# Two relational graph convolution layers followed by slice attention, with residuals

A Trainium2 kernel in raw Bass, and a series of changes to it. Each change is traced through the code, then its result is given.

The kernel normalises 20 tiles of up to 128 nodes, multiplies each by eight relation weights on TensorE, and splits every product into three bf16 parts held in `parts`, which DMAs store to `msg1` and `msg2`. GpSimd gathers the source rows of each edge step into a 16-slot `ring`, and TensorE sums them per destination tile in bank `agg` by matmuls with `onehot`, closing a tile whenever the step number equals the value loaded from `ends`. When a tile closes, layer 0 transforms it for the second convolution, and layer 1 normalises it and adds its product with its slice weights to banks `t0` and `t1`. A tail computes attention between the slices, and an output loop multiplies the stored slice weights by `mix`, alternating banks `c0` and `c1` and the two slots of `res`. Each engine runs its own instruction stream, and counting semaphores order the streams.

## The inputs

The reference program's inputs, by name, type and shape:

~~~text
x: float32 [2500, 256]
src: int32 [40000]
dst: int32 [40000]
edge_type_8: int32 [40000]
L0_gnn_W1: float32 [8, 256, 256]
L0_gnn_self_w1: float32 [256, 256]
L0_gnn_b1: float32 [256]
L0_gnn_W2: float32 [8, 256, 256]
L0_gnn_self_w2: float32 [256, 256]
L0_gnn_b2: float32 [256]
L0_ffn_W_fx: float32 [256, 512]
L0_ffn_b_fx: float32 [512]
L0_ffn_W_x: float32 [256, 512]
L0_ffn_b_x: float32 [512]
L0_ffn_W_slice: float32 [64, 64]
L0_ffn_b_slice: float32 [64]
L0_ffn_W_q: float32 [64, 64]
L0_ffn_W_k: float32 [64, 64]
L0_ffn_W_v: float32 [64, 64]
L0_ffn_W_out: float32 [512, 256]
L0_ffn_b_out: float32 [256]
L0_ffn_temperature: float32 [1, 8, 1, 1]
~~~

## The kernel

This version passes the check below.

~~~python
import concourse.bass as bass
from concourse import mybir
from contextlib import ExitStack
import numpy as np
f32 = mybir.dt.float32
bf16 = mybir.dt.bfloat16
i32 = mybir.dt.int32
u32 = mybir.dt.uint32
ALU = mybir.AluOpType
ACT = mybir.ActivationFunctionType
AX = mybir.AxisListType
P = 128
N, E, D, R = 2500, 40000, 256, 8
K2 = D // P
NT = -(-N // P)
TAIL = N - (NT - 1) * P
ET = -(-E // P)
EC = -(-ET // P)
RING = 16
HALF = RING // 2
STEPS = -(-(ET + NT - 1) // RING) * RING
GROUPS = STEPS // RING
ROW = 3 * D
CH = 4
CW = R * D // CH
H, C, G = 8, 64, 64
HP = H // 2
HG = H * G
EPS_LN = 1e-5
EPS_SLICE = 1e-5
SCALE = float(C) ** -0.5
NO_NODE = 4096
class Chain:
    def __init__(self, eng, sem, it=0, per_turn=0):
        self.eng, self.sem, self.base, self.n = eng, sem, it * per_turn, 0
    def done(self, ins):
        self.n += 1
        ins.then_inc(self.sem, 1)
        self.eng.wait_ge(self.sem, self.base + self.n)
def rgcn_slice_attention(nc, x, src, dst, rel, W1, self_w1, b1, W2, self_w2, b2, W_fx, b_fx, W_x, b_x,
                         W_slice, b_slice, W_q, W_k, W_v, W_out, b_out, temperature, out):
    msg1 = nc.dram_tensor("msg1", (NT * P * R, ROW), bf16, kind="Internal").ap()
    msg2 = nc.dram_tensor("msg2", (NT * P * R, ROW), bf16, kind="Internal").ap()
    msg_tiles = [m.rearrange("(t p r) d -> t p (r d)", p=P, r=R) for m in (msg1, msg2)]
    with ExitStack() as ctx:
        ctx.enter_context(nc.allow_non_contiguous_dma(reason="a few small columns of biases and indices"))
        sb = lambda name, shape, dt=f32: ctx.enter_context(nc.sbuf_tensor(name, shape, dt))
        sem = lambda name: ctx.enter_context(nc.semaphore(name))
        onehot = sb("onehot", [P, STEPS, P], bf16)
        ring = sb("ring", [P, RING, ROW], bf16)
        base = sb("base", [P, NT, D])
        area = sb("area", [P, HP * NT * P])
        wrel = area[:, 0:K2 * R * D].rearrange("p (k m) -> p k m", k=K2)
        o = K2 * R * D
        parts = area[:, o:o + CH * 2 * ROW // 2].bitcast(bf16).rearrange("p (c r h d) -> p c r h d", c=CH, r=2, h=3)
        o += CH * 2 * ROW // 2
        resid = area[:, o:o + 2 * CW].rearrange("p (b m) -> p b m", b=2)
        swT = area[:, :].rearrange("p (a n) -> p a n", a=HP)
        idx = sb("idx", [P, STEPS], i32)
        idx_now = sb("idx_now", [P, RING], u32)
        seg = sb("seg", [P, STEPS])
        wself = sb("wself", [P, K2, D])
        wfx = sb("wfx", [P, K2, HG])
        wlog = sb("wlog", [P, K2, HG])
        wout = sb("wout", [P, HP, D])
        b1_bo = sb("b1_bo", [P, D])
        b2_all = sb("b2_all", [P, D])
        blog = sb("blog", [P, HG])
        xin = sb("xin", [P, 2, D])
        xn = sb("xn", [P, 2, D])
        xT = sb("xT", [P, 2, K2, P])
        logit = sb("logit", [P, HG])
        sw = sb("sw", [P, HG])
        swsum = sb("swsum", [P, HG])
        ident = sb("ident", [P, P])
        ones = sb("ones", [P, P])
        zeros = sb("zeros", [P, D], bf16)
        bd = {n: sb(f"bd_{n}", [P, P]) for n in ("s", "q", "k", "v")}
        bfx_col = sb("bfx_col", [P, HP])
        bx_col = sb("bx_col", [P, HP])
        ends = sb("ends", [1, P], i32)
        eps = sb("eps", [P, 1])
        mask = sb("mask", [P, NT])
        stats = sb("stats", [P, 6])
        mv = sb("mv", [P, 2, 2])
        std = sb("std", [P, 2, 1])
        rstd = sb("rstd", [P, 2, 1])
        hmax = sb("hmax", [P, H])
        hsum = sb("hsum", [P, H])
        ringf = ring[:, :, :].rearrange("p s d -> p (s d)").bitcast(f32)
        ringi = ring[:, :, :].rearrange("p s d -> p (s d)").bitcast(i32)
        at = [0]
        def cut(view, *dims):
            n = int(np.prod(dims))
            got = view[:, at[0]:at[0] + n]
            at[0] += n
            return got.rearrange("p (a b) -> p a b", a=dims[0]) if len(dims) == 2 else got
        src_t, dst_t, rel_t = (cut(ringi, EC, P) for _ in range(3))
        nxt_t, lo_i, hi_i = (cut(ringi, EC) for _ in range(3))
        tile_no = cut(ringf, EC)
        start_lo, start_hi = cut(ringf, EC), cut(ringf, EC)
        row_f, dst_f = cut(ringf, EC, P), cut(ringf, EC, P)
        ge_lo, ge_hi = cut(ringf, EC, STEPS), cut(ringf, EC, STEPS)
        step_no = cut(ringf, STEPS)
        nt_of = cut(ringf, STEPS)
        endc = cut(ringf, 1)
        part_no = cut(ringf, 1)
        assert at[0] <= RING * ROW // 2
        ohf = onehot[:, :, :].rearrange("p s n -> p (s n)").bitcast(f32)
        wx = ohf[:, 0:K2 * HG].rearrange("p (k m) -> p k m", k=K2)
        wxT = ohf[:, 1024:1024 + D]
        bx_all = ohf[:, 1536:1536 + P * HP].rearrange("p (a n) -> p a n", a=HP)
        temp_all = ohf[:, 2048:2048 + H]
        itemp = ohf[:, 2064:2064 + H]
        bsl = ohf[:, 2080:2080 + G]
        le = ohf[:, 2304:2304 + STEPS]
        node_no = sb("node_no", [P, P], bf16)
        at[0] = 0
        ttn = cut(ringf, K2, HG)
        rnorm = cut(ringf, HG)
        cnorm = cut(ringf, HG)
        tokC = cut(ringf, HP, G)
        qkvT = [cut(ringf, HP, G) for _ in range(3)]
        att = cut(ringf, HP, G)
        attT = cut(ringf, HP, P)
        vo = cut(ringf, H, D)
        amax, asum = cut(ringf, HP), cut(ringf, HP)
        assert at[0] <= RING * ROW // 2
        mix = onehot[:, 0:16, :].rearrange("p s n -> p (s n)").bitcast(f32).rearrange("p (a d) -> p a d", a=HP)
        swTile = onehot[:, 16:32, :].rearrange("p s n -> p (s n)").bitcast(f32).rearrange("p (b a n) -> p b a n", b=2, a=HP)
        res = onehot[:, 32:48, :].rearrange("p s n -> p (s n)").bitcast(f32)[:, 0:2 * D].rearrange("p (b d) -> p b d", b=2)
        bank = {n: ctx.enter_context(nc.psum_tensor(n, [P, 512], f32))
                for n in ("agg", "tr", "self", "c0", "c1", "t0", "t1", "misc")}
        agg, chunk = bank["agg"][:, 0:D], [bank["c0"], bank["c1"]]
        xin_full = [sem("xin_full0"), sem("xin_full1")]
        part_sent = [sem(f"part_sent{c}") for c in range(CH)]
        slot_full = [sem(f"slot_full{i}") for i in range(RING)]
        res_sent = [sem("res_sent0"), sem("res_sent1")]
        names = """pads_set consts_set ld_edges ld_small ld_w1 ld_w2 ld_bo dve_prep edges_ready step_mm endc_ready
        ends_mm ends_ready bx_ready wxT_mm wxT_saved wlog_mm wlog_saved onehot_ready
        var_ready std_ready xn_ready tr_done xT_ready self_free self_mm chunk_mm hi_ready res_ready mid_ready lo_ready
        idx_copied rows_ready ring_free agg_done agg_free base_ready
        logit_mm logit_ready exp_ready sw_ready swT_done swT_saved
        norm1_steps norm2_steps base_steps slice_steps swsum_steps tail_steps
        norm_mm ttn_ready tok_mm tok_ready qkv_mm qkv_saved score_mm score_ready score_exp att_ready attT_mm attT_saved
        vo_mm vo_saved mix_mm mix_saved tile_copied out_mm out_added out_ready""".split()
        sems = {name: sem(name) for name in names}
        (pads_set, consts_set, ld_edges, ld_small, ld_w1, ld_w2, ld_bo, dve_prep, edges_ready, step_mm, endc_ready,
         ends_mm, ends_ready, bx_ready, wxT_mm, wxT_saved, wlog_mm, wlog_saved, onehot_ready,
         var_ready, std_ready, xn_ready, tr_done, xT_ready, self_free, self_mm, chunk_mm, hi_ready, res_ready, mid_ready, lo_ready,
         idx_copied, rows_ready, ring_free, agg_done, agg_free, base_ready,
         logit_mm, logit_ready, exp_ready, sw_ready, swT_done, swT_saved,
         norm1_steps, norm2_steps, base_steps, slice_steps, swsum_steps, tail_steps,
         norm_mm, ttn_ready, tok_mm, tok_ready, qkv_mm, qkv_saved, score_mm, score_ready, score_exp, att_ready, attT_mm, attT_saved,
         vo_mm, vo_saved, mix_mm, mix_saved, tile_copied, out_mm, out_added, out_ready) = (sems[name] for name in names)
        VO_BANKS, MIX_BANKS = ("agg", "tr", "self", "c1"), ("t0", "t1")
        past = {e.engine: sem(f"past_{n}") for n, e in (("pool", nc.gpsimd), ("act", nc.scalar), ("dve", nc.vector))}
        def alone(eng):
            eng.sem_inc(past[eng.engine], 1)
        def tile_at(view, j):
            return view[:, bass.ds(j, 1), :].rearrange("p a n -> p (a n)")
        def heads(view):
            return view.rearrange("p (h g) -> p h g", g=G)
        block = ctx.enter_context(nc.Block())
        EDGE_LOADS, SMALL_LOADS = 4 * 3 + EC, 17
        @block.sync
        def _(sp):
            sp.wait_ge(pads_set, 1)
            whole = (E // P) * P
            for arr, t in ((dst, dst_t), (src, src_t), (rel, rel_t)):
                for c in range(EC):
                    lo, hi = c * P * P, min((c + 1) * P * P, whole)
                    sp.dma_start(t[0:(hi - lo) // P, c, :], arr[lo:hi].rearrange("(t e) -> t e", e=P)).then_inc(ld_edges, 16)
                r0 = whole // P - (EC - 1) * P
                sp.dma_start(t[r0:r0 + 1, EC - 1, 0:E - whole], arr[whole:E].rearrange("(t e) -> t e", t=1)).then_inc(ld_edges, 16)
            firsts = dst[P:E:P].rearrange("(t e) -> t e", e=1)
            for c in range(EC):
                m = min(P, ET - 1 - c * P)
                sp.dma_start(nxt_t[0:m, c:c + 1], firsts[c * P:c * P + m, :]).then_inc(ld_edges, 16)
            for par in range(2):
                sp.dma_start(xin[:, par, :], x[par * P:(par + 1) * P, :]).then_inc(xin_full[par], 16)
            for k in range(K2):
                sp.dma_start(wrel[:, k, :].rearrange("p (r m) -> p r m", r=R), W1[:, k * P:(k + 1) * P, :].rearrange("r p m -> p r m")).then_inc(ld_w1, 16)
            sp.dma_start(wself[:, :, :], self_w1.rearrange("(k p) m -> p k m", p=P)).then_inc(ld_w1, 16)
            def send_table(jj, full):
                for par in range(2):
                    j = jj * 2 + par
                    for c in range(CH):
                        sp.wait_ge(lo_ready, j * CH + c + 1)
                        sp.dma_start(msg_tiles[0][bass.ds(j, 1), :, c * 2 * ROW:(c + 1) * 2 * ROW].rearrange("a p d -> (a p) d"),
                                     parts[:, c, :, :, :].rearrange("p r h d -> p (r h d)")).then_inc(part_sent[c], 16)
                    if full:
                        sp.wait_ge(xn_ready, j + 1)
                    if par < full:
                        sp.dma_start(xin[:, par, :], x[bass.ds((j + 2) * P, P), :]).then_inc(xin_full[par], 16)
                    elif full:
                        sp.dma_start(xin[0:TAIL, par, :], x[N - TAIL:N, :]).then_inc(xin_full[par], 16)
            with sp.Fori(0, NT // 2 - 2) as jj:
                send_table(jj, 2)
            send_table(NT // 2 - 2, 1)
            send_table(NT // 2 - 1, 0)
            sp.wait_ge(chunk_mm, NT * CH)
            for k in range(K2):
                sp.dma_start(wrel[:, k, :].rearrange("p (r m) -> p r m", r=R), W2[:, k * P:(k + 1) * P, :].rearrange("r p m -> p r m")).then_inc(ld_w2, 16)
            sp.dma_start(wself[:, :, :], self_w2.rearrange("(k p) m -> p k m", p=P)).then_inc(ld_w2, 16)
            with sp.Fori(0, 2 * GROUPS) as g:
                for i in range(RING):
                    sp.wait_ge(slot_full[i], (g + 1) * 16)
                    sp.sem_inc(rows_ready, 1)
            with sp.Fori(0, NT // 2 - 1) as jj:
                for par in range(2):
                    sp.wait_ge(out_ready, jj * 2 + par + 1)
                    sp.dma_start(out[bass.ds((jj * 2 + par) * P, P), :], res[:, par, :]).then_inc(res_sent[par], 16)
            sp.wait_ge(out_ready, NT - 1)
            sp.dma_start(out[(NT - 2) * P:(NT - 1) * P, :], res[:, 0, :]).then_inc(res_sent[0], 16)
            sp.wait_ge(out_ready, NT)
            sp.dma_start(out[N - TAIL:N, :], res[0:TAIL, 1, :]).then_inc(res_sent[1], 16)
            for par in range(2):
                sp.wait_ge(res_sent[par], 16 * (NT // 2))
        @block.gpsimd
        def _(pool):
            nc.gpsimd.memset(dst_t, NO_NODE)
            nc.gpsimd.memset(src_t, 0)
            nc.gpsimd.memset(rel_t, 0)
            nc.gpsimd.memset(nxt_t, NO_NODE).then_inc(pads_set, 1)
            nc.gpsimd.memset(ones[:, :], 1.0)
            nc.gpsimd.memset(zeros[:, :], 0.0)
            nc.gpsimd.memset(swsum[:, :], 0.0)
            nc.gpsimd.memset(eps[:, :], EPS_LN)
            nc.gpsimd.memset(mask[:, :], 1.0)
            for m in bd.values():
                nc.gpsimd.memset(m[:, :], 0.0)
            nc.gpsimd.iota(tile_no, [[P, EC]], base=0, channel_multiplier=1, allow_small_or_imprecise_dtypes=True)
            nc.gpsimd.iota(step_no, [[1, STEPS]], base=0, channel_multiplier=0, allow_small_or_imprecise_dtypes=True)
            nc.gpsimd.iota(part_no, [[0, 1]], base=0, channel_multiplier=1, allow_small_or_imprecise_dtypes=True)
            nc.gpsimd.iota(node_no[:, :], [[1, P]], base=0, channel_multiplier=0, allow_small_or_imprecise_dtypes=True)
            nc.gpsimd.memset(ident[:, :], 0.0).then_inc(pads_set, 1)
            pool.wait_ge(pads_set, 2)
            nc.gpsimd.affine_select(out=ident[:, :], in_=ident[:, :], compare_op=ALU.not_equal, fill=1.0, base=0,
                                    pattern=[[-1, P]], channel_multiplier=1)
            last = mask[:, NT - 1:NT]
            nc.gpsimd.affine_select(out=last, in_=last, compare_op=ALU.is_gt, fill=0.0, base=TAIL,
                                    pattern=[[0, 1]], channel_multiplier=-1).then_inc(consts_set, 1)
            def gather(layer):
                with pool.Fori(0, GROUPS) as g:
                    for h in range(2):
                        pool.wait_ge(ring_free, (g + layer * GROUPS) * RING + (h + 1) * HALF)
                        nc.gpsimd.tensor_copy(idx_now[:, h * HALF:(h + 1) * HALF],
                                              idx[:, bass.ds(g * RING + h * HALF, HALF)]).then_inc(idx_copied, 1)
                        pool.wait_ge(idx_copied, (g + layer * GROUPS) * 2 + h + 1)
                        alone(pool)
                        for i in range(h * HALF, (h + 1) * HALF):
                            nc.gpsimd.indirect_dma_start(
                                ring[:, i, :], None, (msg1, msg2)[layer],
                                bass.IndirectOffsetOnAxis(ap=idx_now[:, i:i + 1], axis=0)).then_inc(slot_full[i], 16)
            for layer in range(2):
                for c in range(CH):
                    pool.wait_ge(part_sent[c], 16 * NT * (layer + 1))
                gather(layer)
        @block.scalar
        def _(act):
            n = 0
            act.wait_ge(consts_set, 1)
            for name, w in (("s", W_slice), ("q", W_q), ("k", W_k), ("v", W_v)):
                for h2 in range(2):
                    act.dma_start(bd[name][h2 * C:(h2 + 1) * C, h2 * C:(h2 + 1) * C], w).then_inc(ld_small, 16)
                    n += 1
            for t, a in ((b1_bo, b1), (b2_all, b2)):
                act.dma_start(t[:, :], a.rearrange("(a n) -> a n", a=1).to_broadcast([P, D])).then_inc(ld_small, 16)
                n += 1
            act.dma_start(bsl, b_slice.rearrange("(a n) -> a n", a=1).to_broadcast([P, G])).then_inc(ld_small, 16)
            act.dma_start(temp_all, temperature.rearrange("a h b c -> a (h b c)").to_broadcast([P, H])).then_inc(ld_small, 16)
            act.dma_start(bfx_col[:, :], b_fx.rearrange("(a p) -> p a", p=P)).then_inc(ld_small, 16)
            act.dma_start(bx_col[:, :], b_x.rearrange("(a p) -> p a", p=P)).then_inc(ld_small, 16)
            act.dma_start(wx, W_x.rearrange("(k p) m -> p k m", p=P)).then_inc(ld_small, 16)
            act.dma_start(wfx[:, :, :], W_fx.rearrange("(k p) m -> p k m", p=P)).then_inc(ld_small, 16)
            act.dma_start(wout[:, :, :], W_out.rearrange("(a p) m -> p a m", p=P)).then_inc(ld_small, 16)
            n += 7
            assert n == SMALL_LOADS
            for a in range(HP):
                act.wait_ge(wxT_mm, a + 1)
                if a:
                    act.wait_ge(wlog_mm, a)
                nc.scalar.copy(wxT, bank["tr"][:, 0:D]).then_inc(wxT_saved, 1)
            def split(tile, j, send):
                for c in range(CH):
                    if send:
                        act.wait_ge(part_sent[c], tile * 16)
                    elif c == 0:
                        with act.If(j > 0):
                            for cc in range(CH):
                                act.wait_ge(part_sent[cc], j * 16)
                            alone(act)
                    act.wait_ge(chunk_mm, tile * CH + c + 1)
                    p3 = parts[:, c, :, :, :]
                    nc.scalar.copy(p3[:, :, 0, :], chunk[c % 2][:, :].rearrange("p (r d) -> p r d", r=2)).then_inc(hi_ready, 1)
                    act.wait_ge(res_ready, tile * CH + c + 1 + 2)
                    nc.scalar.copy(p3[:, :, 1, :], resid[:, c % 2, :].rearrange("p (r d) -> p r d", r=2)).then_inc(mid_ready, 1)
                    if send:
                        act.wait_ge(lo_ready, tile * CH + c + 1)
                        act.dma_start(msg_tiles[1][bass.ds(j, 1), :, c * 2 * ROW:(c + 1) * 2 * ROW].rearrange("a p d -> (a p) d"),
                                      p3.rearrange("p r h d -> p (r h d)")).then_inc(part_sent[c], 16)
            with act.Fori(0, NT) as j:
                act.wait_ge(var_ready, j + 1)
                nc.scalar.activation(std[:, 0, :], mv[:, 0, 1:2], ACT.Sqrt, bias=eps[:, :], scale=1.0).then_inc(std_ready, 1)
                act.wait_ge(tr_done, j + 1)
                nc.scalar.copy(xT[:, 0, :, :].rearrange("p k n -> p (k n)"), bank["tr"][:, 0:D]).then_inc(xT_ready, 1)
                split(j, j, False)
            act.dma_start(xin[:, 0, :], x[0:P, :]).then_inc(xin_full[0], 16)
            def hidden(j):
                act.wait_ge(tr_done, j + NT + 1)
                nc.scalar.copy(xT[:, 0, :, :].rearrange("p k n -> p (k n)"), bank["tr"][:, 0:D]).then_inc(xT_ready, 1)
                split(j + NT, j, True)
                act.wait_ge(base_ready, j + 1)
            with act.Fori(0, NT - 2) as j:
                hidden(j)
                act.dma_start(xin[:, 0, :], x[bass.ds((j + 1) * P, P), :]).then_inc(xin_full[0], 16)
            hidden(NT - 2)
            act.dma_start(xin[0:TAIL, 0, :], x[N - TAIL:N, :]).then_inc(xin_full[0], 16)
            hidden(NT - 1)
            act.dma_start(b1_bo[:, :], b_out.rearrange("(a n) -> a n", a=1).to_broadcast([P, D])).then_inc(ld_bo, 16)
            act.sem_inc(swT_saved, 1)
            with act.Fori(0, NT) as j:
                act.wait_ge(var_ready, j + NT + 1)
                nc.scalar.activation(std[:, 0, :], mv[:, 0, 1:2], ACT.Sqrt, bias=eps[:, :], scale=1.0).then_inc(std_ready, 1)
                act.wait_ge(tr_done, j + 2 * NT + 1)
                nc.scalar.copy(xT[:, 0, :, :].rearrange("p k n -> p (k n)"), bank["tr"][:, 0:D]).then_inc(xT_ready, 1)
                act.wait_ge(logit_ready, j + 1)
                nc.scalar.activation(logit[:, :], logit[:, :], ACT.Exp).then_inc(exp_ready, 1)
                act.wait_ge(swT_done, j + 1)
                nc.scalar.copy(swT[:, :, bass.ds(j * P, P)], chunk[1][:, :].rearrange("p (a n) -> p a n", a=HP)).then_inc(swT_saved, 1)
            act.wait_ge(qkv_mm, 1)
            for n3, name in enumerate(("agg", "tr", "self")):
                nc.scalar.copy(qkvT[n3], bank[name][:, 0:HP * G].rearrange("p (a g) -> p a g", a=HP)).then_inc(qkv_saved, 1)
            act.wait_ge(score_ready, 1)
            nc.scalar.activation(att, att, ACT.Exp, scale=SCALE).then_inc(score_exp, 1)
            act.wait_ge(vo_mm, 1)
            for h2 in range(2):
                for half in range(2):
                    nc.scalar.copy(vo[0:G, 4 * half + h2:4 * half + h2 + 3:2, :],
                                   bank[VO_BANKS[2 * h2 + half]][0:G, :].rearrange("p (h d) -> p h d", h=2)).then_inc(vo_saved, 1)
            act.wait_ge(mix_mm, 1)
            for half, name in enumerate(MIX_BANKS):
                nc.scalar.copy(mix[:, 2 * half:2 * half + 2, :], bank[name][:, :].rearrange("p (a d) -> p a d", a=2)).then_inc(mix_saved, 1)
            with act.Fori(0, NT // 2) as jj:
                for par in range(2):
                    j = jj * 2 + par
                    act.wait_ge(out_mm, j + 1)
                    nc.scalar.copy(swTile[:, par, :, :], swT[:, :, bass.ds(j * P, P)]).then_inc(tile_copied, 1)
        @block.vector
        def _(dve):
            ch = Chain(dve, dve_prep)
            dve.wait_ge(ld_edges, 16 * EDGE_LOADS)
            dve.wait_ge(consts_set, 1)
            ch.done(nc.vector.tensor_scalar(out=lo_i, in0=dst_t[:, :, 0], scalar1=7, scalar2=None, op0=ALU.logical_shift_right))
            nc.vector.memset(lo_i[0:1, 0:1], 0)
            ch.done(nc.vector.tensor_scalar(out=hi_i, in0=nxt_t, scalar1=7, scalar2=None, op0=ALU.logical_shift_right))
            ch.done(nc.vector.tensor_tensor(out=start_lo, in0=lo_i, in1=tile_no, op=ALU.add))
            ch.done(nc.vector.scalar_tensor_tensor(out=start_hi, in0=hi_i, scalar=1.0, in1=tile_no, op0=ALU.add, op1=ALU.add))
            for c in range(EC):
                nc.vector.tensor_scalar(out=ge_lo[:, c, :], in0=step_no, scalar1=start_lo[:, c:c + 1], scalar2=None, op0=ALU.is_ge)
                ch.done(nc.vector.tensor_scalar(out=ge_hi[:, c, :], in0=step_no, scalar1=start_hi[:, c:c + 1], scalar2=None, op0=ALU.is_ge))
            nc.vector.tensor_tensor(out=ge_hi, in0=ge_lo, in1=ge_hi, op=ALU.subtract)
            nc.vector.scalar_tensor_tensor(out=row_f, in0=src_t, scalar=float(R), in1=rel_t, op0=ALU.mult, op1=ALU.add)
            nc.vector.tensor_copy(dst_f, dst_t).then_inc(edges_ready, 1)
            dve.wait_ge(step_mm, 1)
            ch.done(nc.vector.scalar_tensor_tensor(out=nt_of, in0=step_no, scalar=1.0, in1=bank["agg"][:, 0:STEPS], op0=ALU.add, op1=ALU.subtract))
            nc.vector.tensor_copy(idx[:, :], bank["self"][:, 0:STEPS])
            nc.vector.scalar_tensor_tensor(out=seg[:, :], in0=nt_of, scalar=-float(P), in1=bank["misc"][:, 0:STEPS],
                                           op0=ALU.mult, op1=ALU.add)
            ch.done(nc.vector.tensor_scalar(out=le, in0=nt_of, scalar1=part_no, scalar2=None, op0=ALU.is_le))
            nc.vector.tensor_reduce(out=endc, in_=le, axis=AX.X, op=ALU.add).then_inc(endc_ready, 1)
            dve.wait_ge(ends_mm, 1)
            ch.done(nc.vector.tensor_scalar(out=ends[:, :], in0=bank["tr"][0:1, 0:P], scalar1=-1.0, scalar2=None, op0=ALU.add))
            nc.vector.memset(ends[0:1, NT:], 1 << 20).then_inc(ends_ready, 1)
            dve.wait_ge(ld_small, 16 * SMALL_LOADS)
            ch.done(nc.vector.tensor_scalar(out=itemp, in0=temp_all, scalar1=0.1, scalar2=5.0, op0=ALU.max, op1=ALU.min))
            ch.done(nc.vector.reciprocal(itemp, itemp))
            nc.vector.tensor_copy(bx_all, bx_col[:, :].rearrange("p (a n) -> p a n", n=1).to_broadcast([P, HP, P])).then_inc(bx_ready, 1)
            for a in range(HP):
                dve.wait_ge(wlog_mm, a + 1)
                pair = slice(a * P, (a + 1) * P)
                two = itemp[:, 2 * a:2 * a + 2].rearrange("p (h g) -> p h g", g=1).to_broadcast([P, 2, G])
                for k in range(K2):
                    nc.vector.tensor_tensor(out=heads(wlog[:, k, pair]), in0=heads(chunk[0][:, k * P:(k + 1) * P]), in1=two, op=ALU.mult)
                ch.done(nc.vector.tensor_tensor(out=heads(blog[:, pair]), in0=heads(chunk[0][:, 2 * P:3 * P]),
                                        in1=bsl.rearrange("p (a g) -> p a g", a=1).to_broadcast([P, 2, G]), op=ALU.add))
                nc.vector.tensor_tensor(out=heads(blog[:, pair]), in0=heads(blog[:, pair]), in1=two, op=ALU.mult).then_inc(wlog_saved, 1)
            nc.vector.sem_inc(res_ready, 2)
            nc.vector.sem_inc(self_free, 1)
            dve.wait_ge(wlog_saved, HP)
            def norm(c, rows, n, par):
                alone(dve)
                c.done(nc.vector.bn_stats(stats[:, :], rows))
                alone(dve)
                ins = nc.vector.bn_aggr(mv[:, 0, :], stats[:, :])
                ins.then_inc(var_ready, 1)
                dve.wait_ge(std_ready, n + 1)
                c.done(nc.vector.reciprocal(rstd[:, 0, :], std[:, 0, :]))
                return nc.vector.tensor_scalar(out=xn[:, par, :], in0=rows, scalar1=mv[:, 0, 0:1], scalar2=rstd[:, 0, :],
                                               op0=ALU.subtract, op1=ALU.mult)
            def split(tile):
                for c in range(CH):
                    p3 = parts[:, c, :, :, :]
                    left = resid[:, c % 2, :].rearrange("p (r d) -> p r d", r=2)
                    dve.wait_ge(hi_ready, tile * CH + c + 1)
                    nc.vector.tensor_tensor(out=left, in0=chunk[c % 2][:, :].rearrange("p (r d) -> p r d", r=2),
                                            in1=p3[:, :, 0, :], op=ALU.subtract).then_inc(res_ready, 1)
                    dve.wait_ge(mid_ready, tile * CH + c + 1)
                    nc.vector.tensor_tensor(out=p3[:, :, 2, :], in0=left, in1=p3[:, :, 1, :], op=ALU.subtract).then_inc(lo_ready, 1)
            def one_hots(g):
                nc.vector.tensor_tensor(
                    out=onehot[:, bass.ds(g * RING, RING), :],
                    in0=node_no[:, :].rearrange("p (a n) -> p a n", a=1).to_broadcast([P, RING, P]),
                    in1=seg[:, bass.ds(g * RING, RING)].rearrange("p (s a) -> p s a", a=1).to_broadcast([P, RING, P]),
                    op=ALU.is_equal).then_inc(onehot_ready, 1)
            with dve.Fori(0, NT // 2) as jj:
                c = Chain(dve, norm1_steps, jj, 4)
                for par in range(2):
                    j = jj * 2 + par
                    dve.wait_ge(xin_full[par], (jj + 1) * 16)
                    norm(c, xin[:, par, :], j, par).then_inc(xn_ready, 1)
                    dve.wait_ge(self_mm, j + 1)
                    nc.vector.tensor_tensor(out=tile_at(base, j), in0=bank["self"][:, 0:D], in1=b1_bo[:, :], op=ALU.add).then_inc(self_free, 1)
                    split(j)
                    one_hots(j)
                assert c.n == 4
            for g in range(NT, GROUPS):
                one_hots(g)
            with dve.Fori(0, NT) as j:
                dve.wait_ge(agg_done, j + 1)
                nc.vector.tensor_tensor(out=xn[:, 0, :], in0=agg, in1=tile_at(base, j), op=ALU.add).then_inc(agg_free, 1)
                dve.wait_ge(agg_free, j + 1)
                nc.vector.tensor_scalar(out=xn[:, 0, :], in0=xn[:, 0, :], scalar1=0.0, scalar2=None, op0=ALU.max).then_inc(xn_ready, 1)
                dve.wait_ge(self_mm, j + NT + 1)
                dve.wait_ge(xin_full[0], (j + NT // 2 + 1) * 16)
                nc.vector.tensor_tensor(out=tile_at(base, j), in0=bank["self"][:, 0:D], in1=xin[:, 0, :], op=ALU.add).then_inc(self_free, 1)
                dve.wait_ge(self_free, j + NT + 2)
                nc.vector.tensor_tensor(out=tile_at(base, j), in0=tile_at(base, j), in1=b2_all[:, :], op=ALU.add).then_inc(base_ready, 1)
                split(j + NT)
            with dve.Fori(0, NT) as j:
                c = Chain(dve, slice_steps, j, 7)
                rows = tile_at(base, j)
                dve.wait_ge(agg_done, j + NT + 1)
                nc.vector.tensor_tensor(out=rows, in0=agg, in1=rows, op=ALU.add).then_inc(agg_free, 1)
                dve.wait_ge(agg_free, j + NT + 1)
                norm(c, rows, j + NT, 0).then_inc(xn_ready, 1)
                dve.wait_ge(logit_mm, j + 1)
                c.done(nc.vector.tensor_tensor(out=logit[:, :], in0=chunk[0][:, :], in1=blog[:, :], op=ALU.add))
                c.done(nc.vector.tensor_reduce(out=hmax[:, :], in_=heads(logit[:, :]), axis=AX.X, op=ALU.max))
                nc.vector.tensor_tensor(out=heads(logit[:, :]), in0=heads(logit[:, :]),
                                        in1=hmax[:, :].rearrange("p (h g) -> p h g", g=1).to_broadcast([P, H, G]),
                                        op=ALU.subtract).then_inc(logit_ready, 1)
                dve.wait_ge(exp_ready, j + 1)
                c.done(nc.vector.tensor_reduce(out=hsum[:, :], in_=heads(logit[:, :]), axis=AX.X, op=ALU.add))
                c.done(nc.vector.reciprocal(hsum[:, :], hsum[:, :]))
                c.done(nc.vector.tensor_scalar(out=hsum[:, :], in0=hsum[:, :], scalar1=mask[:, bass.ds(j, 1)], scalar2=None, op0=ALU.mult))
                nc.vector.tensor_tensor(out=heads(sw[:, :]), in0=heads(logit[:, :]),
                                        in1=hsum[:, :].rearrange("p (h g) -> p h g", g=1).to_broadcast([P, H, G]),
                                        op=ALU.mult).then_inc(sw_ready, 1)
                dve.wait_ge(sw_ready, j + 1)
                nc.vector.tensor_tensor(out=swsum[:, :], in0=swsum[:, :], in1=sw[:, :], op=ALU.add).then_inc(swsum_steps, 1)
                assert c.n == 7
            ch = Chain(dve, tail_steps)
            dve.wait_ge(norm_mm, 1)
            nrm = bank["misc"][:, :]
            ch.done(nc.vector.tensor_scalar(out=rnorm, in0=nrm, scalar1=EPS_SLICE, scalar2=None, op0=ALU.add))
            ch.done(nc.vector.reciprocal(rnorm, rnorm))
            for m in range(K2):
                nc.vector.tensor_tensor(out=ttn[:, m, :], in0=bank[f"t{m}"][:, :], in1=rnorm, op=ALU.mult).then_inc(ttn_ready, 1)
            ch.done(nc.vector.tensor_tensor(out=cnorm, in0=nrm, in1=rnorm, op=ALU.mult))
            for h2 in range(2):
                rows = slice(h2 * C, (h2 + 1) * C)
                ch.done(nc.vector.tensor_tensor(
                    out=tokC[rows, :, :], in0=cnorm[rows, :].rearrange("p (a n) -> p a n", a=HP)[:, :, h2 * G:(h2 + 1) * G],
                    in1=bfx_col[rows, :].rearrange("p (a n) -> p a n", n=1).to_broadcast([C, HP, G]), op=ALU.mult))
            dve.wait_ge(tok_mm, 1)
            for h2 in range(2):
                rows = slice(h2 * C, (h2 + 1) * C)
                nc.vector.tensor_tensor(
                    out=tokC[rows, :, :], in0=tokC[rows, :, :],
                    in1=bank["c0"][rows, :].rearrange("p (a n) -> p a n", a=HP)[:, :, h2 * G:(h2 + 1) * G],
                    op=ALU.add).then_inc(tok_ready, 1)
            dve.wait_ge(score_mm, 1)
            for h2 in range(2):
                rows = slice(h2 * G, (h2 + 1) * G)
                s3 = bank[f"t{h2}"][rows, 0:HP * G].rearrange("p (a g) -> p a g", a=HP)
                ch.done(nc.vector.tensor_reduce(out=amax[rows, :], in_=s3, axis=AX.X, op=ALU.max))
                ch.done(nc.vector.tensor_tensor(out=att[rows, :, :], in0=s3,
                                                in1=amax[rows, :].rearrange("p (a n) -> p a n", n=1).to_broadcast([G, HP, G]), op=ALU.subtract))
            nc.vector.sem_inc(score_ready, 1)
            dve.wait_ge(score_exp, 1)
            ch.done(nc.vector.tensor_reduce(out=asum, in_=att, axis=AX.X, op=ALU.add))
            ch.done(nc.vector.reciprocal(asum, asum))
            nc.vector.tensor_tensor(out=att, in0=att, in1=asum.rearrange("p (a n) -> p a n", n=1).to_broadcast([P, HP, G]),
                                    op=ALU.mult).then_inc(att_ready, 1)
            dve.wait_ge(attT_mm, 1)
            nc.vector.tensor_copy(attT[0:G, :, :], bank["misc"][0:G, :].rearrange("p (a n) -> p a n", a=HP)).then_inc(attT_saved, 1)
            dve.wait_ge(ld_bo, 16)
            nc.vector.sem_inc(out_added, 2)
            with dve.Fori(0, NT // 2) as jj:
                for par in range(2):
                    j = jj * 2 + par
                    with dve.If(jj > 0):
                        dve.wait_ge(res_sent[par], jj * 16)
                        alone(dve)
                    dve.wait_ge(out_mm, 2 + j + 1)
                    nc.vector.tensor_tensor(out=res[:, par, :], in0=bank[f"c{par}"][:, 0:D], in1=tile_at(base, j), op=ALU.add).then_inc(out_added, 1)
                    dve.wait_ge(out_added, j + 3)
                    nc.vector.tensor_tensor(out=res[:, par, :], in0=res[:, par, :], in1=b1_bo[:, :], op=ALU.add).then_inc(out_ready, 1)
        @block.tensor
        def _(pe):
            mm = nc.tensor.matmul
            pe.wait_ge(consts_set, 1)
            pe.wait_ge(edges_ready, 1)
            for lhsT, rhs, to in ((None, ge_lo, "agg"), (row_f, ge_hi, "self"), (dst_f, ge_hi, "misc")):
                for c in range(EC):
                    last = mm(bank[to][:, 0:STEPS], ones[:, :] if lhsT is None else lhsT[:, c, :], rhs[:, c, :],
                              start=(c == 0), stop=(c == EC - 1))
            last.then_inc(step_mm, 1)
            pe.wait_ge(endc_ready, 1)
            mm(bank["tr"][0:1, 0:P], endc, ident[:, :], start=True, stop=True).then_inc(ends_mm, 1)
            pe.wait_ge(ends_ready, 1)
            pe.wait_ge(bx_ready, 1)
            for a in range(HP):
                pair = slice(a * P, (a + 1) * P)
                if a:
                    pe.wait_ge(wxT_saved, a)
                for k in range(K2):
                    last = nc.tensor.transpose(bank["tr"][:, k * P:(k + 1) * P], wx[:, k, pair], ident[:, :])
                last.then_inc(wxT_mm, 1)
                pe.wait_ge(wxT_saved, a + 1)
                if a:
                    pe.wait_ge(wlog_saved, a)
                for k in range(K2):
                    mm(chunk[0][:, k * P:(k + 1) * P], wxT[:, k * P:(k + 1) * P], bd["s"][:, :], start=True, stop=True)
                mm(chunk[0][:, 2 * P:3 * P], bx_all[:, a, :], bd["s"][:, :], start=True, stop=True).then_inc(wlog_mm, 1)
            def transform(tile, par):
                pe.wait_ge(xn_ready, tile + 1)
                for k in range(K2):
                    last = nc.tensor.transpose(bank["tr"][:, k * P:(k + 1) * P], xn[:, par, k * P:(k + 1) * P], ident[:, :])
                last.then_inc(tr_done, 1)
                pe.wait_ge(xT_ready, tile + 1)
                pe.wait_ge(self_free, tile + 1)
                for k in range(K2):
                    last = mm(bank["self"][:, 0:D], xT[:, 0, k, :], wself[:, k, :], start=(k == 0), stop=(k == K2 - 1))
                last.then_inc(self_mm, 1)
                for c in range(CH):
                    pe.wait_ge(res_ready, tile * CH + c + 1)
                    for k in range(K2):
                        last = mm(chunk[c % 2][:, :], xT[:, 0, k, :], wrel[:, k, c * CW:(c + 1) * CW], start=(k == 0), stop=(k == K2 - 1))
                    last.then_inc(chunk_mm, 1)
            pe.wait_ge(wlog_saved, HP)
            pe.wait_ge(ld_w1, 16 * (K2 + 1))
            with pe.Fori(0, NT // 2) as jj:
                for par in range(2):
                    transform(jj * 2 + par, par)
            def clear(out):
                return mm(out, zeros[:, 0:P], zeros[:, :], start=True, stop=True, skip_group_check=True)
            def slices(t):
                pe.wait_ge(xn_ready, t + 2 * NT + 1)
                for k in range(K2):
                    last = nc.tensor.transpose(bank["tr"][:, k * P:(k + 1) * P], xn[:, 0, k * P:(k + 1) * P], ident[:, :])
                last.then_inc(tr_done, 1)
                pe.wait_ge(xT_ready, t + 2 * NT + 1)
                for k in range(K2):
                    last = mm(chunk[0][:, :], xT[:, 0, k, :], wlog[:, k, :], start=(k == 0), stop=(k == K2 - 1))
                last.then_inc(logit_mm, 1)
                pe.wait_ge(sw_ready, t + 1)
                for m in range(K2):
                    mm(bank[f"t{m}"][:, :], xn[:, 0, m * P:(m + 1) * P], sw[:, :], start=False, stop=True, skip_group_check=True)
                pe.wait_ge(swT_saved, t + 1)
                for a in range(HP):
                    last = nc.tensor.transpose(chunk[1][:, a * P:(a + 1) * P], sw[:, a * P:(a + 1) * P], ident[:, :])
                last.then_inc(swT_done, 1)
            tile = pe.alloc_register("tile")
            end = pe.alloc_register("end")
            pe.sem_inc(ring_free, RING)
            pe.wait_ge(onehot_ready, GROUPS)
            clear(agg)
            for layer in range(2):
                pe.reg_mov(tile, 0)
                pe.reg_mov(end, pe.value_load(ends[0:1, 0:1]))
                if layer:
                    pe.wait_ge(self_free, 2 * NT + 1)
                    for m in range(K2):
                        mm(bank[f"t{m}"][:, :], zeros[:, 0:P], onehot[:, 0:4, :].rearrange("p s n -> p (s n)"),
                           start=True, stop=True, skip_group_check=True)
                with pe.Fori(0, GROUPS) as g:
                    with pe.Fori(0, RING) as i:
                        s = g * RING + i
                        pe.wait_ge(rows_ready, s + layer * STEPS + 1)
                        for part in range(3):
                            last = mm(agg, onehot[:, bass.ds(s, 1), :].rearrange("p a n -> p (a n)"),
                                      ring[:, bass.ds(i, 1), part * D:(part + 1) * D].rearrange("p a n -> p (a n)"),
                                      start=False, stop=True, skip_group_check=True)
                        last.then_inc(ring_free, 1)
                        with pe.If(pe.snap(end) == s):
                            mm(agg, zeros[:, 0:P], zeros[:, :], start=False, stop=True, skip_group_check=True).then_inc(agg_done, 1)
                            t = pe.snap(tile, min_val=0, max_val=NT - 1)
                            pe.wait_ge(agg_free, t + layer * NT + 1)
                            clear(agg)
                            if layer == 0:
                                pe.wait_ge(ld_w2, 16 * (K2 + 1))
                                transform(t + NT, 0)
                            else:
                                slices(t)
                            pe.reg_add(tile, tile, 1)
                            t2 = pe.snap(tile, min_val=0, max_val=NT)
                            pe.reg_mov(end, pe.value_load(ends[0:1, bass.ds(t2, 1)]))
            pe.wait_ge(swsum_steps, NT)
            mm(bank["misc"][:, :], ones[:, :], swsum[:, :], start=True, stop=True).then_inc(norm_mm, 1)
            pe.wait_ge(ttn_ready, K2)
            for a in range(HP):
                pair = slice(a * P, (a + 1) * P)
                for k in range(K2):
                    last = mm(bank["c0"][:, pair], wfx[:, k, pair], ttn[:, k, pair], start=(k == 0), stop=(k == K2 - 1))
            last.then_inc(tok_mm, 1)
            pe.wait_ge(tok_ready, 2)
            tok = tokC.rearrange("p a g -> p (a g)")
            for name, to in (("q", "agg"), ("k", "tr"), ("v", "self")):
                last = mm(bank[to][:, 0:HP * G], bd[name][:, :], tok, start=True, stop=True)
            last.then_inc(qkv_mm, 1)
            pe.wait_ge(qkv_saved, 3)
            qT, kT, vT = qkvT
            for h2 in range(2):
                rows = slice(h2 * G, (h2 + 1) * G)
                for a in range(HP):
                    last = mm(bank[f"t{h2}"][rows, a * G:(a + 1) * G], qT[rows, a, :], kT[rows, a, :], start=True, stop=True)
            last.then_inc(score_mm, 1)
            for h2 in range(2):
                rows = slice(h2 * G, (h2 + 1) * G)
                for a in range(HP):
                    last = mm(bank[VO_BANKS[2 * h2 + a // 2]][0:G, (a % 2) * D:(a % 2 + 1) * D], vT[rows, a, :], wout[rows, a, :], start=True, stop=True)
            last.then_inc(vo_mm, 1)
            pe.wait_ge(att_ready, 1)
            for a in range(HP):
                last = nc.tensor.transpose(bank["misc"][0:G, a * P:(a + 1) * P], att[:, a, :], ident[:, :])
            last.then_inc(attT_mm, 1)
            pe.wait_ge(attT_saved, 1)
            pe.wait_ge(vo_saved, 4)
            for h2 in range(2):
                rows = slice(h2 * G, (h2 + 1) * G)
                for a in range(HP):
                    last = mm(bank[MIX_BANKS[a // 2]][rows, (a % 2) * D:(a % 2 + 1) * D], attT[0:G, a, rows], vo[0:G, 2 * a + h2, :], start=True, stop=True)
            last.then_inc(mix_mm, 1)
            pe.wait_ge(mix_saved, 2)
            pe.sem_inc(out_mm, 2)
            with pe.Fori(0, NT // 2) as jj:
                for par in range(2):
                    j = jj * 2 + par
                    pe.wait_ge(tile_copied, j + 1)
                    pe.wait_ge(out_added, j + 1)
                    for a in range(HP):
                        last = mm(bank[f"c{par}"][:, 0:D], swTile[:, par, a, :], mix[:, a, :], start=(a == 0), stop=(a == HP - 1))
                    last.then_inc(out_mm, 1)
_INS = ['x', 'src', 'dst', 'edge_type_8', 'L0_gnn_W1', 'L0_gnn_self_w1', 'L0_gnn_b1', 'L0_gnn_W2', 'L0_gnn_self_w2', 'L0_gnn_b2',
        'L0_ffn_W_fx', 'L0_ffn_b_fx', 'L0_ffn_W_x', 'L0_ffn_b_x', 'L0_ffn_W_slice', 'L0_ffn_b_slice', 'L0_ffn_W_q', 'L0_ffn_W_k',
        'L0_ffn_W_v', 'L0_ffn_W_out', 'L0_ffn_b_out', 'L0_ffn_temperature']
def kernel(**inputs):
    import concourse.bacc as bacc
    from concourse.bass_utils import run_bass_kernel_spmd
    nc = bacc.Bacc("TRN2", target_bir_lowering=False, num_devices=1)
    arrays, args = {}, []
    for name in _INS:
        a = np.ascontiguousarray(inputs[name])
        arrays[f"in_{name}"] = a
        args.append(nc.dram_tensor(f"in_{name}", a.shape, mybir.dt.from_np(a.dtype), kind="ExternalInput").ap())
    out = nc.dram_tensor("out", (N, D), f32, kind="ExternalOutput").ap()
    rgcn_slice_attention(nc, *args, out)
    r = run_bass_kernel_spmd(nc, [arrays], core_ids=[0])
    return r.results[0]["out"]
~~~

## The check

Each version is built for the chip and then run in the instruction-level simulator with its race detector on. The run must end, and the outputs must be finite and agree with the reference within bounds. A version can fail by a data race (a PSUM bank conflict among them), a semaphore race, a deadlock, NaN or inf, wrong values, a read of memory that it has not written, or a refusal by the build. The simulator fills memory that was never written with NaN and refuses most reads of bytes that still belong to an earlier tile.

## Change 1, to the kernel above

This one passes the check and is taken as given; a later change starts from it.

~~~diff
--- before.py
+++ after.py
@@ -154,9 +154,8 @@
          norm_mm, ttn_ready, tok_mm, tok_ready, qkv_mm, qkv_saved, score_mm, score_ready, score_exp, att_ready, attT_mm, attT_saved,
          vo_mm, vo_saved, mix_mm, mix_saved, tile_copied, out_mm, out_added, out_ready) = (sems[name] for name in names)
         VO_BANKS, MIX_BANKS = ("agg", "tr", "self", "c1"), ("t0", "t1")
-        past = {e.engine: sem(f"past_{n}") for n, e in (("pool", nc.gpsimd), ("act", nc.scalar), ("dve", nc.vector))}
         def alone(eng):
-            eng.sem_inc(past[eng.engine], 1)
+            eng.wait_ge(consts_set, 1)
         def tile_at(view, j):
             return view[:, bass.ds(j, 1), :].rearrange("p a n -> p (a n)")
         def heads(view):
~~~

## Change 2, on top of change 1

~~~diff
--- before.py
+++ after.py
@@ -154,8 +154,6 @@
          norm_mm, ttn_ready, tok_mm, tok_ready, qkv_mm, qkv_saved, score_mm, score_ready, score_exp, att_ready, attT_mm, attT_saved,
          vo_mm, vo_saved, mix_mm, mix_saved, tile_copied, out_mm, out_added, out_ready) = (sems[name] for name in names)
         VO_BANKS, MIX_BANKS = ("agg", "tr", "self", "c1"), ("t0", "t1")
-        def alone(eng):
-            eng.wait_ge(consts_set, 1)
         def tile_at(view, j):
             return view[:, bass.ds(j, 1), :].rearrange("p a n -> p (a n)")
         def heads(view):
@@ -247,7 +245,6 @@
                         nc.gpsimd.tensor_copy(idx_now[:, h * HALF:(h + 1) * HALF],
                                               idx[:, bass.ds(g * RING + h * HALF, HALF)]).then_inc(idx_copied, 1)
                         pool.wait_ge(idx_copied, (g + layer * GROUPS) * 2 + h + 1)
-                        alone(pool)
                         for i in range(h * HALF, (h + 1) * HALF):
                             nc.gpsimd.indirect_dma_start(
                                 ring[:, i, :], None, (msg1, msg2)[layer],
@@ -283,14 +280,14 @@
                 nc.scalar.copy(wxT, bank["tr"][:, 0:D]).then_inc(wxT_saved, 1)
             def split(tile, j, send):
                 for c in range(CH):
+                    act.wait_ge(chunk_mm, tile * CH + c + 1)
                     if send:
                         act.wait_ge(part_sent[c], tile * 16)
-                    elif c == 0:
-                        with act.If(j > 0):
-                            for cc in range(CH):
-                                act.wait_ge(part_sent[cc], j * 16)
-                            alone(act)
-                    act.wait_ge(chunk_mm, tile * CH + c + 1)
+                    elif send is None:
+                        if c == 0:
+                            with act.If(j > 0):
+                                for cc in range(CH):
+                                    act.wait_ge(part_sent[cc], j * 16)
                     p3 = parts[:, c, :, :, :]
                     nc.scalar.copy(p3[:, :, 0, :], chunk[c % 2][:, :].rearrange("p (r d) -> p r d", r=2)).then_inc(hi_ready, 1)
                     act.wait_ge(res_ready, tile * CH + c + 1 + 2)
@@ -304,7 +301,7 @@
                 nc.scalar.activation(std[:, 0, :], mv[:, 0, 1:2], ACT.Sqrt, bias=eps[:, :], scale=1.0).then_inc(std_ready, 1)
                 act.wait_ge(tr_done, j + 1)
                 nc.scalar.copy(xT[:, 0, :, :].rearrange("p k n -> p (k n)"), bank["tr"][:, 0:D]).then_inc(xT_ready, 1)
-                split(j, j, False)
+                split(j, j, None)
             act.dma_start(xin[:, 0, :], x[0:P, :]).then_inc(xin_full[0], 16)
             def hidden(j):
                 act.wait_ge(tr_done, j + NT + 1)
@@ -389,9 +386,7 @@
             nc.vector.sem_inc(self_free, 1)
             dve.wait_ge(wlog_saved, HP)
             def norm(c, rows, n, par):
-                alone(dve)
                 c.done(nc.vector.bn_stats(stats[:, :], rows))
-                alone(dve)
                 ins = nc.vector.bn_aggr(mv[:, 0, :], stats[:, :])
                 ins.then_inc(var_ready, 1)
                 dve.wait_ge(std_ready, n + 1)
@@ -500,10 +495,9 @@
             with dve.Fori(0, NT // 2) as jj:
                 for par in range(2):
                     j = jj * 2 + par
+                    dve.wait_ge(out_mm, 2 + j + 1)
                     with dve.If(jj > 0):
                         dve.wait_ge(res_sent[par], jj * 16)
-                        alone(dve)
-                    dve.wait_ge(out_mm, 2 + j + 1)
                     nc.vector.tensor_tensor(out=res[:, par, :], in0=bank[f"c{par}"][:, 0:D], in1=tile_at(base, j), op=ALU.add).then_inc(out_added, 1)
                     dve.wait_ge(out_added, j + 3)
                     nc.vector.tensor_tensor(out=res[:, par, :], in0=res[:, par, :], in1=b1_bo[:, :], op=ALU.add).then_inc(out_ready, 1)
@@ -574,6 +568,7 @@
                 last.then_inc(swT_done, 1)
             tile = pe.alloc_register("tile")
             end = pe.alloc_register("end")
+            pe.reg_mov(tile, 0)
             pe.sem_inc(ring_free, RING)
             pe.wait_ge(onehot_ready, GROUPS)
             clear(agg)
~~~

The helper `alone` and its calls go, some waits in ScalarE's `split` and in VectorE's output loop change order, and `tile` gets an additional `reg_mov`. Two things are to be checked: whether the `part_sent` and `res_sent` waits that now end their `If` bodies hold back the next writes of `parts` and `res`, and whether `bn_aggr` reads `stats` only after `bn_stats` has completed.

`split(j, j, None)` reaches the `elif send is None` branch, and at `c == 0` with `j > 0` it waits on all four `part_sent[cc]` for `j * 16`. SP adds 16 per chunk and tile, so this covers tiles 0 to `j - 1`. ScalarE must pass these waits before the copies that follow the `If`. In the second layer each chunk waits for `tile * 16`. Taking `chunk_mm` first closes no circle, because TensorE's matmuls for that chunk wait on `xT_ready`, `self_free` and `res_ready`, never on `part_sent`. On VectorE, `res_sent[par]` at `jj * 16` covers the slot's `jj` earlier stores and precedes the `tensor_tensor` that writes `res`.

`bn_stats` goes through `c.done`, which adds 1 to `norm1_steps` or `slice_steps` on completion and waits for `base + n`. The trips make 4 and 7 such steps, matching the asserts and `per_turn`, so `bn_aggr` starts only when `stats` is complete.

The additional `reg_mov` writes the same 0 that each layer's own `pe.reg_mov(tile, 0)` writes again.

Verdict: it passes the check.

Result: the version passed the check.

## Change 3, on top of change 2

~~~diff
--- before.py
+++ after.py
@@ -154,6 +154,9 @@
          norm_mm, ttn_ready, tok_mm, tok_ready, qkv_mm, qkv_saved, score_mm, score_ready, score_exp, att_ready, attT_mm, attT_saved,
          vo_mm, vo_saved, mix_mm, mix_saved, tile_copied, out_mm, out_added, out_ready) = (sems[name] for name in names)
         VO_BANKS, MIX_BANKS = ("agg", "tr", "self", "c1"), ("t0", "t1")
+        past = {e.engine: sem(f"past_{n}") for n, e in (("pool", nc.gpsimd), ("act", nc.scalar), ("dve", nc.vector))}
+        def alone(eng):
+            eng.sem_inc(past[eng.engine], 1)
         def tile_at(view, j):
             return view[:, bass.ds(j, 1), :].rearrange("p a n -> p (a n)")
         def heads(view):
@@ -301,7 +304,7 @@
                 nc.scalar.activation(std[:, 0, :], mv[:, 0, 1:2], ACT.Sqrt, bias=eps[:, :], scale=1.0).then_inc(std_ready, 1)
                 act.wait_ge(tr_done, j + 1)
                 nc.scalar.copy(xT[:, 0, :, :].rearrange("p k n -> p (k n)"), bank["tr"][:, 0:D]).then_inc(xT_ready, 1)
-                split(j, j, None)
+                split(j, j, False)
             act.dma_start(xin[:, 0, :], x[0:P, :]).then_inc(xin_full[0], 16)
             def hidden(j):
                 act.wait_ge(tr_done, j + NT + 1)
@@ -386,7 +389,9 @@
             nc.vector.sem_inc(self_free, 1)
             dve.wait_ge(wlog_saved, HP)
             def norm(c, rows, n, par):
+                alone(dve)
                 c.done(nc.vector.bn_stats(stats[:, :], rows))
+                alone(dve)
                 ins = nc.vector.bn_aggr(mv[:, 0, :], stats[:, :])
                 ins.then_inc(var_ready, 1)
                 dve.wait_ge(std_ready, n + 1)
@@ -495,9 +500,10 @@
             with dve.Fori(0, NT // 2) as jj:
                 for par in range(2):
                     j = jj * 2 + par
-                    dve.wait_ge(out_mm, 2 + j + 1)
                     with dve.If(jj > 0):
                         dve.wait_ge(res_sent[par], jj * 16)
+                        alone(dve)
+                    dve.wait_ge(out_mm, 2 + j + 1)
                     nc.vector.tensor_tensor(out=res[:, par, :], in0=bank[f"c{par}"][:, 0:D], in1=tile_at(base, j), op=ALU.add).then_inc(out_added, 1)
                     dve.wait_ge(out_added, j + 3)
                     nc.vector.tensor_tensor(out=res[:, par, :], in0=res[:, par, :], in1=b1_bo[:, :], op=ALU.add).then_inc(out_ready, 1)
@@ -568,7 +574,6 @@
                 last.then_inc(swT_done, 1)
             tile = pe.alloc_register("tile")
             end = pe.alloc_register("end")
-            pe.reg_mov(tile, 0)
             pe.sem_inc(ring_free, RING)
             pe.wait_ge(onehot_ready, GROUPS)
             clear(agg)
~~~

The `past` semaphores and `alone` return for VectorE, the first-layer call of ScalarE's `split` passes `False` for `send`, and the additional `reg_mov` of `tile` goes. Two things are to be checked: whether each write of `res` waits for the `res_sent` count of its previous store, and whether each first-layer copy into `parts` waits for the `part_sent` count of the DMA still reading it.

Each store of slot `par` by SP adds 16 to `res_sent[par]`. In trip `jj` the `If(jj > 0)` body waits for `jj * 16`, the count of that slot's `jj` earlier stores, ahead of the `tensor_tensor` that writes `res[:, par, :]`. In trip 0 nothing has been stored, so this place holds.

`split(j, j, False)` fails `if send`, and it also fails `elif send is None`, so ScalarE's first-layer `split` issues no `part_sent` wait at all. `parts[:, c]` is a single buffer per chunk, reused by every tile. SP starts the DMA of tile 0, chunk 0 to `msg1` once `lo_ready` is 1.

For tile 1 ScalarE's `split` waits only for `chunk_mm` to reach 5 and then copies into `p3[:, :, 0, :]` of chunk 0. That count rests on `xT_ready`, `self_free` and `res_ready`, and VectorE's share of these rests on `xin_full`, `std_ready`, `self_mm`, `hi_ready` and `mid_ready`. None of them depends on `part_sent[0]`. The copy can overwrite bytes the DMA is still reading, and `msg1` then holds mixed rows.

Verdict: it fails with a data race.

Result: the version failed with a data race.

~~~text
RaceCondition: Single-core race (core 0)
WRITE(area) without proper synchronization with prior op READ(area) that updates part_sent0 to 16, but this WRITE only waited on part_sent0 >= 0. The prior op is SDMA packets on HWDGE queue of SP (qSPDynamicHW) engines 0,1,2,3,4,5,6,7,8,9,10,11,12,13,14,15 (#20 on engine 0).
Prior Instruction I-89 :  SP DMACopy out=[dt.bfloat16@msg1_set:R[SP_tmp_87][[6144, 128], [1, 1536]], R64[SP_bcreg1_lo:SP_bcreg1_hi]] in=[dt.bfloat16@area_set+8192:[[20480, 128], [1, 1536]], R64[SP_bcreg1_lo:SP_bcreg1_hi]] queue=qSPDynamicHW mode=Copy oob_is_err=True cce_op=AluOpType.bypass single_packet=False ant_dge_precooked=True  update:S[part_sent0]+=16
[cut]
~~~

## Change 4, on top of change 2

~~~diff
--- before.py
+++ after.py
@@ -568,7 +568,6 @@
                 last.then_inc(swT_done, 1)
             tile = pe.alloc_register("tile")
             end = pe.alloc_register("end")
-            pe.reg_mov(tile, 0)
             pe.sem_inc(ring_free, RING)
             pe.wait_ge(onehot_ready, GROUPS)
             clear(agg)
@@ -600,8 +599,8 @@
                             else:
                                 slices(t)
                             pe.reg_add(tile, tile, 1)
-                            t2 = pe.snap(tile, min_val=0, max_val=NT)
-                            pe.reg_mov(end, pe.value_load(ends[0:1, bass.ds(t2, 1)]))
+                            t2 = pe.snap(tile, min_val=layer * NT, max_val=(layer + 1) * NT)
+                            pe.reg_mov(end, pe.value_load(ends[0:1, bass.ds(t2 - layer * NT, 1)]))
             pe.wait_ge(swsum_steps, NT)
             mm(bank["misc"][:, :], ones[:, :], swsum[:, :], start=True, stop=True).then_inc(norm_mm, 1)
             pe.wait_ge(ttn_ready, K2)
@@ -644,7 +643,12 @@
                 for par in range(2):
                     j = jj * 2 + par
                     pe.wait_ge(tile_copied, j + 1)
-                    pe.wait_ge(out_added, j + 1)
+                    if par == 0:
+                        with pe.If(jj > 0):
+                            pe.wait_ge(out_added, j - 1)
+                    else:
+                        with pe.If(jj > 0):
+                            pe.wait_ge(out_added, j - 1)
                     for a in range(HP):
                         last = mm(bank[f"c{par}"][:, 0:D], swTile[:, par, a, :], mix[:, a, :], start=(a == 0), stop=(a == HP - 1))
                     last.then_inc(out_mm, 1)
~~~

The early `reg_mov` of `tile` goes, `t2` gets bounds and an `ends` index offset by `layer * NT`, and TensorE's output loop waits on `out_added` for `j - 1` when `jj > 0`. Two things are to be checked: whether `tile` lies within those bounds in both layers, and whether that `out_added` count implies that VectorE has read bank `c{par}` for tile `j - 2`.

Each layer still begins with `pe.reg_mov(tile, 0)`, and `reg_add` adds 1 per closed tile. In layer 0 `t2` runs from 1 to 20, inside its bounds of 0 and 20, and the index equals `t2`. In layer 1 the register restarts at 0, so after the first closed tile `t2` is 1, while the bounds say 20 to 40. The index `t2 - layer * NT` is then 1 - 20 = -19, and `value_load` reads 19 elements before the start of `ends`, outside the tensor.

`out_added` still starts at 2 and gains 1 per tile that VectorE reads, so the read of tile `j - 2` brings it to `j + 1`. The new target `j - 1` is already met by tile `j - 4`. `tile_copied` rests on `out_mm`, which counts matmuls and not reads, so the matmul can overwrite bank `c{par}` under VectorE's read. That is a second fault.

TensorE executes the layer 1 load before its output loop, so the address outside `ends` is met first.

Verdict: the build refuses it.

Result: the version was refused by the build.

~~~text
AssertionError: register address 0x2000037134 for ends decodes to partition 0, byte -76 of its row (1 partitions x 512 bytes at 0x37180): outside the tile (a partition offset encoded as tile base + flat offset lands here)
~~~

## Change 5, on top of change 2

~~~diff
--- before.py
+++ after.py
@@ -491,7 +491,6 @@
             dve.wait_ge(attT_mm, 1)
             nc.vector.tensor_copy(attT[0:G, :, :], bank["misc"][0:G, :].rearrange("p (a n) -> p a n", a=HP)).then_inc(attT_saved, 1)
             dve.wait_ge(ld_bo, 16)
-            nc.vector.sem_inc(out_added, 2)
             with dve.Fori(0, NT // 2) as jj:
                 for par in range(2):
                     j = jj * 2 + par
@@ -568,7 +567,6 @@
                 last.then_inc(swT_done, 1)
             tile = pe.alloc_register("tile")
             end = pe.alloc_register("end")
-            pe.reg_mov(tile, 0)
             pe.sem_inc(ring_free, RING)
             pe.wait_ge(onehot_ready, GROUPS)
             clear(agg)
~~~

VectorE's initial increment of `out_added` by 2 is removed, as is TensorE's `reg_mov` of `tile` ahead of the layer loop. Two things are to be checked: whether `tile` is 0 before its first `snap` in each layer, and whether the increments of `out_added` that remain reach the `j + 1` TensorE waits for and the `j + 3` VectorE waits for.

`pe.reg_mov(tile, 0)` still opens each pass of the layer loop, ahead of both `snap` calls on `tile`, and nothing reads the register before it. `tile` is 0 at the first closed tile of each layer.

What remains to raise `out_added` is the `.then_inc(out_added, 1)` on VectorE's first `tensor_tensor` in the output loop, one per tile. TensorE does `pe.sem_inc(out_mm, 2)` and enters its loop. For `j = 0` the `tile_copied` wait is met, since ScalarE needs `out_mm` at only 1. TensorE then waits for `out_added` to reach 1, and the count is 0. VectorE's first `tensor_tensor` stands behind `dve.wait_ge(out_mm, 2 + j + 1)`, a target of 3. `out_mm` is 2, and the third increment comes from the matmul TensorE has not issued. Each engine waits for the other.

VectorE's own wait for `j + 3` is a second fault, since after tile `j` the count would be only `j + 1`. It stands behind the `out_mm` wait, so the circle closes first.

Verdict: it deadlocks.

Result: the version deadlocked.

~~~text
DeadlockException: Deadlock detected!
simulate(): machine quiescent with 21 timeline(s) still parked — deadlock:
  Core 0: PE waits for DVE, DVE waits for PE.
  The program has branches, so an instruction said to be still to come may never run.
  Core 0: PE is stuck at I-1597 (Matmult, kernel.py:647): out_added (Sem191) is 0 and must be >= 1. DVE I-1176 (TensorTensor, kernel.py:500) would add 1, but comes 4 instructions after I-1171, where DVE is stuck; 1 more instruction would add to it.
  Core 0: DVE is stuck at I-1171 (CompareAndBranch): out_mm (Sem190) is 2 and must be >= 3. PE I-1600 (Matmult, kernel.py:647) would add 1, but comes 3 instructions after I-1597, where PE is stuck; 1 more instruction would add to it.
[cut]
~~~
